# A change to a kernel

A Trainium2 kernel in raw Bass. Each change is traced through the code before it is run; then its result is given, and at the end why.

## The inputs

From the reference program:

~~~python
kernel_name = 'mk_prb_d2_jaxref_r8_999e2d'
~~~

The reference program's inputs, by name, type and shape:

~~~text
L0_attn_x: float32 [4, 512, 128]
L0_attn_Wq: float32 [128, 128]
L0_attn_Wk: float32 [128, 128]
L0_attn_Wv: float32 [128, 128]
L0_attn_Wo: float32 [128, 128]
L0_attn_bo: float32 [128]
L0_ffn_w_gate: int32 [384, 128]
L0_ffn_w_up: int32 [384, 128]
L0_ffn_w_down: int32 [128, 384]
L1_attn_w_qkv: float32 [3072, 128]
L1_attn_w_out: float32 [128, 1024]
L1_attn_b_out: float32 [128]
L1_ffn_g1: float32 [128]
L1_ffn_g2: float32 [128]
L1_ffn_w_down: float32 [128, 64]
L1_ffn_wq: float32 [64, 64]
L1_ffn_wk: float32 [64, 64]
L1_ffn_wv: float32 [64, 64]
L1_ffn_w_up: float32 [64, 128]
L1_ffn_router_w: float32 [128, 8]
L1_ffn_w1: float32 [8, 128, 256]
L1_ffn_w2: float32 [8, 256, 128]
L1_ffn_w3: float32 [8, 128, 256]
~~~

## The kernel

This version passes the check below. Parts that the changes do not touch are left out, as marked.

~~~python
from contextlib import ExitStack
import concourse.bass as bass
from concourse import mybir
import numpy as np
F32 = mybir.dt.float32
BF16 = mybir.dt.bfloat16
I32 = mybir.dt.int32
U32 = mybir.dt.uint32
ALU = mybir.AluOpType
ACT = mybir.ActivationFunctionType
AX = mybir.AxisListType
P = 128
BATCH, N, D = 4, 512, 128
T = N // P
H = 16
HD0, HD1, HDH = 8, 4, 64
HIDDEN = 384
FC0 = HIDDEN // P
EXPERTS, F = 8, 256
FC1 = F // P
BLOCK = 16
LEVELS = 4
LN_EPS, RMS_EPS, H_EPS = 1e-5, 1e-5, 1e-8
W_SCALE = 1.0 / 127.0
NEG = -1e30
R, C = 2, H // 2
G, GH = 4, 4
SLOT = 64
MROW = 48
Q_PARTS = (0, 1, 2, 0, 1, 0)
K_PARTS = (0, 0, 0, 1, 1, 2)
XT = T + 2
UNITS = G * XT // 2
SOFT = GH * T
P_RING = 4
L0_AT = 5
OT_AT = 5
MT_AT = 3
LEAD = (G, 2)
BESIDE = {
    "start": [("hidden", 0, 0), ("hidden", 0, 1)],
    "xnT": [("hidden", 1, 0), ("hidden", 1, 1)],
    "rope": [("output", 0), ("hidden", 2, 0), ("hidden", 2, 1)],
    "ffn": [("output", 1), ("hidden", 3, 0), ("hidden", 3, 1), ("output", 2), ("hidden", 4, 0), ("hidden", 4, 1),
            ("output", 3)],
    ("max", 0, 6): [("hidden", 5, 0)], ("max", 0, 12): [("hidden", 5, 1)], ("max", 0, 14): [("output", 4)],
    ("max", 1, 4): [("hidden", 6, 0)], ("max", 1, 10): [("hidden", 6, 1)], ("max", 1, 14): [("output", 5)],
    ("max", 2, 4): [("hidden", 7, 0)], ("max", 2, 10): [("hidden", 7, 1)], ("max", 2, 14): [("output", 6)],
    ("max", 3, 4): [("output", 7)],
}
EXPERT_ORDER = [item for items in BESIDE.values() for item in items]
def product_plan():
    plans = {}
    state = {}
    def begin(section):
        state.update(plan={}, uses=[0] * 4, signals=[0] * 4)
        plans[section] = (state["plan"], state["uses"], state["signals"])
    def use(pair, *key, signalled=True):
        state["uses"][pair] += 1
        state["signals"][pair] += signalled
        state["plan"][key] = (pair, state["uses"][pair], state["signals"][pair])
    def expert(kind, e, fc=0):
        if kind == "hidden":
            use(1 + fc % 2, "ehid", e, fc)
        else:
            use(3, "ey", e)
    def beside(on, place):
        for item in BESIDE.get(place, []) if on else []:
            expert(*item)
    def attention(a, on):
        lead = LEAD[a]
        def maxima(g, i):
            use(0, "smax", a, g, i)
            if g and i == MT_AT:
                use(3, "mT", a, g - 1)
        for g in range(lead):
            for i in range(SOFT):
                maxima(g, i)
                if a == 0:
                    beside(on, ("max", g, i))
        if lead == G:
            use(3, "mT", a, G - 1)
        for g in range(G):
            for i in range(SOFT):
                use(1, "st", a, g, i)
                if i == 0:
                    use(2, "oT", a, g, signalled=False)
                if g + lead < G:
                    maxima(g + lead, i)
                if lead < G and g + lead == G and i == MT_AT:
                    use(3, "mT", a, G - 1)
                if g and i == OT_AT:
                    use(3, "o", a, g - 1)
        use(3, "o", a, G - 1)
        use(3, "aoT", a)
    def head(on):
        beside(on, "start")
        use(3, "xnT")
        beside(on, "xnT")
        use(0, "rope", 0)
        use(1, "rope", 1)
        use(3, "v0")
        beside(on, "rope")
        for f in range(FC0):
            use((0, 3)[f % 2], "ffn", f)
        beside(on, "ffn")
        attention(0, on)
        use(2, "out0")
# ... lines 109 to 115 left out
    def rest():
        use(3, "xn1T")
        use(3, "hT")
        use(0, "c")
        use(1, "rope", 2)
        use(0, "v1")
        project(0)
        for u in range(UNITS + 2):
            if u < UNITS:
                use(u % 2, "hs", u)
                if u % 3 == 2 and u // 3 + 1 < G:
                    project(u // 3 + 1)
            if u >= 2 and (u - 2) % 3 == 0:
                use(2, "hy", (u - 2) // 3, signalled=False)
        use(3, "asum")
        for t in range(T):
            for half in range(2):
                use(3, "spread", t, half)
        use(2, "hout")
        attention(1, False)
        use(2, "up1")
        use(3, "tT")
        use(3, "logit")
# ... lines 139 to 148 left out
PLANS = product_plan()
class Batch:
    def __init__(self, section, reg, ahead):
        self.section, self.reg, self.ahead = section, reg, ahead
    def count(self, per_batch, k):
        k += per_batch * self.ahead
        return k if self.section != "body" else self.reg * per_batch + k
    def plan_count(self, kind, pair, k):
        first, body = PLANS["first"][kind][pair], PLANS["body"][kind][pair]
        if self.section == "first":
            return k
        if self.section == "last":
            return first + (BATCH - 1) * body + k
        return self.reg * body + (first + k)
RINGS = {"smax", "st", "oT", "o", "mT", "hqk", "hv", "spread", "ey"}
def ring_before(plan):
    reader = {"smax": "dve", "mT": "dve", "o": "dve", "spread": "dve", "ey": "dve", "st": "act", "oT": "act",
              "hqk": "act", "hv": "act"}
    last, found = {}, {}
    for key, (pair, _, _) in plan.items():
        before = last.get(pair)
        found[key] = before is not None and reader.get(key[0], 0) == reader.get(before[0], 1)
        last[pair] = key
    return found
LAST_KIND = {section: ring_before(plan[0]) for section, plan in PLANS.items()}
def build(nc, dram, out):
    ctx = ExitStack()
    with ctx:
        def sb(name, shape, dt=F32):
            return ctx.enter_context(nc.sbuf_tensor(name, shape, dt))
        psum = ctx.enter_context(nc.psum_tensor("psum", [P, 8, N], F32))
        primed = []
        def sem(name, per_batch=0, prime=False):
            s = ctx.enter_context(nc.semaphore(name))
            if prime:
                primed.append(s)
            return s, per_batch, int(prime)
        w = {name: sb("w_" + name, shape) for name, shape in RESIDENT.items()}
        w_f = {name: sb("f_" + name, [P, HIDDEN]) for name in ("gate", "up", "down")}
        zeros = sb("zeros", [P, N], BF16)
        scratch = sb("scratch", [P, 24])
        ident_b = sb("ident_b", [P, P], BF16)
        hidden = sb("hidden", [P, 2, P], BF16)
        x_sb = sb("x_sb", [P, T, D])
        xn = sb("xn", [P, T, D])
        xnT = sb("xnT", [P, N])
# ... lines 195 to 197 left out
        hT = sb("hT", [P, N])
# ... lines 199 to 204 left out
        rot = sb("rot", [P, 4, N])
# ... lines 206 to 208 left out
        maxima = sb("maxima", [P, 2, SOFT])
# ... lines 210 to 216 left out
        aoT = sb("aoT", [P, N])
# ... lines 218 to 228 left out
        wide = sb("wide", [P, 8, N])
# ... lines 230 to 237 left out
        top_f = sb("top_f", [P, T, 2])
        route = sb("route", [P, 6, T, EXPERTS])
        route_s = sb("route_s", [P, 4, T])
        filled = [sem(f"filled_{i}", prime=True) for i in range(4)]
        drained = [sem(f"drained_{i}", prime=True) for i in range(4)]
        setup_pool = sem("setup_pool")
        setup_dve = sem("setup_dve")
        in_first = sem("in_first")
# ... lines 246 to 281 left out
        def nth(s, b, k):
            assert k + s[2] > 0
            return s[0], b.count(s[1], k + s[2])
        def fill(b, *key):
            pair, _, signal = PLANS[b.section][0][key]
            return filled[pair][0], b.plan_count(2, pair, signal + 1)
        def drain(b, *key):
            pair, use, _ = PLANS[b.section][0][key]
            return drained[pair][0], b.plan_count(1, pair, use + 1)
        def room(b, *key):
            pair, use, _ = PLANS[b.section][0][key]
            held = 2 if key[0] in RINGS and use > 1 and LAST_KIND[b.section][key] else 1
            return drained[pair][0], b.plan_count(1, pair, use - held + 1)
        def ends(b, *key):
            return filled[PLANS[b.section][0][key][0]][0], 1
        def frees(b, *key):
            return drained[PLANS[b.section][0][key][0]][0], 1
        def bank(b, *key):
            pair, use, _ = PLANS[b.section][0][key]
            return 2 * pair + (use % 2 if key[0] in RINGS else 0)
        def batches(engine, first, body, last):
            first(Batch("first", 0, 0), None)
            with engine.Fori(0, BATCH - 1) as reg:
                body(Batch("body", reg, 0))
                first(Batch("body", reg, 1), Batch("body", reg, 0))
            body(Batch("last", 0, BATCH - 1))
            last(Batch("last", 0, BATCH - 1))
        def beside(moe, place, do):
            for item in BESIDE.get(place, []) if moe else []:
                do(moe, *item)
        def apart(dve, at):
            dve.memset(scratch[:, at:at + 1], 0.0)
# ... lines 314 to 353 left out
            def attention(b, a):
                sp.wait_ge(*nth(pv_done, b, a * G * SOFT))
                stack(b, a)
                for g in range(G):
                    maxima_rows(b, a, g)
# ... lines 359 to 362 left out
            def head(b, moe):
                attention(b, 0)
                if moe:
                    store(moe, drain(moe, "ey", EXPERTS - 1))
            def rest(b):
                if b.section == "body":
                    sp.wait_ge(*nth(stats_done, b, 4 * T))
                    load_x(Batch(b.section, b.reg, b.ahead + 1))
                attention(b, 1)
# ... lines 372 to 395 left out
            def head(b, moe):
                pool.wait_ge(*nth(stats_done, b, 2 * T))
                inverse_root(b, 0, mv[:, :, 1], 0)
                pool.wait_ge(*nth(xn_done, b, T))
                pool.tensor_tensor(x_sb[:, :, :], x_sb[:, :, :],
                                   w["bo"][:, :].unsqueeze(1).to_broadcast([P, T, D]), ALU.add)\
                    .then_inc(xb_done[0], 1)
# ... lines 403 to 451 left out
        def _(act):
# ... lines 453 to 455 left out
            for name in REST:
                act.dma_start(w[name][:], dram[name]).then_inc(in_rest[0], 16)
            act.wait_ge(in_first[0], 16 * len(FIRST))
            act.wait_ge(setup_pool[0], SETUP_POOL)
            def split(b, k, src, side):
                act.wait_ge(*nth(rot_done, b, k + 1))
                if k < 2:
                    act.wait_ge(*nth(stack_in[1], b, 0))
                else:
                    act.wait_ge(*nth(stack_in[0], b, 16 * STACK_DMAS[0]))
                act.activation(parts[:, side, 0, :], src, ACT.Copy).then_inc(hi_done[0], 1)
                act.wait_ge(*nth(rem_done, b, k + 1))
                act.activation(parts[:, side, 1, :], src, ACT.Copy).then_inc(mid_done[0], 1)
            def attention(b, a):
                for g in range(G):
                    for i in range(SOFT):
                        n = (a * G + g) * SOFT + i
                        width = N - (i % T) * P
                        act.wait_ge(*fill(b, "st", a, g, i))
                        act.wait_ge(*nth(pv_done, b, max(n - P_RING + 1, 0)))
                        act.activation(probs[:, n % P_RING, 0:width], psum[:, bank(b, "st", a, g, i), 0:width],
                                       ACT.Exp, scale=(1.0 / HD0, 1.0 / HD1 ** 0.5)[a])\
                            .then_inc(*frees(b, "st", a, g, i))
                        if i == OT_AT - 3 and g:
                            output(b, a, g - 1)
                output(b, a, G - 1)
                act.wait_ge(*fill(b, "aoT", a))
                act.activation(aoT[:, :], psum[:, bank(b, "aoT", a), :], ACT.Copy).then_inc(*frees(b, "aoT", a))
            def output(b, a, g):
                act.wait_ge(*nth(pv_done, b, (a * G + g + 1) * SOFT))
                if g:
                    act.wait_ge(*fill(b, "o", a, g - 1))
                act.activation(o_sb[:, :], psum[:, bank(b, "oT", a, g), :], ACT.Copy).then_inc(*frees(b, "oT", a, g))
            def expert(b, kind, e, fc=0):
                if kind == "output":
                    return
                n = e * FC1 + fc
                act.wait_ge(*fill(b, "ehid", e, fc))
                if e:
                    act.wait_ge(*drain(b, "ehid", e - 1, fc))
                act.activation(esilu[fc], psum[:, bank(b, "ehid", e, fc), :], ACT.Silu)\
                    .then_inc(esilu_done[0], 1)
            def head(b, moe):
                beside(moe, "start", expert)
                act.wait_ge(*fill(b, "xnT"))
                act.activation(xnT[:, :], psum[:, bank(b, "xnT"), :], ACT.Copy).then_inc(*frees(b, "xnT"))
                beside(moe, "xnT", expert)
                split(b, 0, rot[:, 0, :], 0)
                act.wait_ge(*fill(b, "v0"))
                act.activation(v_aug[:, :, :, 0:HD0],
                               psum[:, bank(b, "v0"), :].rearrange("p (t h d) -> p t h d", t=T, h=H), ACT.Copy)\
                    .then_inc(*frees(b, "v0"))
                split(b, 1, rot[:, 2, :], 1)
                beside(moe, "rope", expert)
                for f in range(FC0):
                    act.wait_ge(*fill(b, "ffn", f))
                    if f >= 2:
                        act.wait_ge(*drain(b, "ffn", f - 2))
                    act.activation(silu[f % 2], psum[:, bank(b, "ffn", f), :], ACT.Silu, scale=W_SCALE)\
                        .then_inc(silu_done[0], 1)
                beside(moe, "ffn", expert)
                for g in range(G):
                    for i in range(SOFT):
                        beside(moe, ("max", g, i), expert)
                attention(b, 0)
            def rest(b):
                act.wait_ge(*fill(b, "xn1T"))
                act.activation(xn1T[:, :], psum[:, bank(b, "xn1T"), :], ACT.Copy).then_inc(*frees(b, "xn1T"))
                act.wait_ge(in_rest[0], 16 * len(REST))
                act.wait_ge(*fill(b, "hT"))
                act.activation(hT[:, :], psum[:, bank(b, "hT"), :], ACT.Copy, scale=w["g1"][:, 0:1])\
                    .then_inc(*frees(b, "hT"))
                act.wait_ge(*fill(b, "c"))
                act.activation(cT[:, :], psum[0:64, bank(b, "c"), :], ACT.Copy).then_inc(*frees(b, "c"))
# ... lines 530 to 534 left out
                def take_projection(g):
                    for cc in range(2):
                        for side, dst in enumerate((qT, kT)):
                            for ext in range(2):
                                act.wait_ge(*fill(b, "hqk", g, cc, side, ext))
                                if g and cc == 0 and side == 0 and ext == 0:
                                    act.wait_ge(*fill(b, "hs", 3 * g - 1))
# ... lines 542 to 570 left out
            def last(b):
                for item in EXPERT_ORDER:
                    expert(b, *item)
# ... lines 574 to 580 left out
                dve.tensor_tensor(y, psum[:, bank(b, "spread", t, half), :].rearrange("p (c n) -> p c n", c=4),
                                  y, ALU.mult).then_inc(*frees(b, "spread", t, half))
        def wide_of(s):
            return s.unsqueeze(2).to_broadcast([P, T, EXPERTS])
# ... lines 585 to 592 left out
        def router_start(dve, b):
            link, steps = chain(dve, b, 0)
            dve.wait_ge(*fill(b, "logit"))
            dve.tensor_copy(logit[:, :, :], psum[:, bank(b, "logit"), 0:T * EXPERTS].rearrange(
                "p (t e) -> p t e", t=T)).then_inc(*frees(b, "logit"))
            dve.wait_ge(*drain(b, "logit"))
            apart(dve, 4)
            for t in range(T):
                link(dve.max(top[:, t, :], logit[:, t, :]), wait=t == T - 1)
            link(dve.tensor_tensor(route[:, 0, :, :], logit[:, :, :], wide_of(top[:, :, 0]), ALU.subtract))
            assert steps[0] == ROUTE_SUB
# ... lines 604 to 622 left out
        def add_expert(dve, b, e):
            dve.wait_ge(*fill(b, "ey", e))
            if e == 0:
                dve.wait_ge(*nth(acc_done, b, 1))
            else:
                dve.wait_ge(*drain(b, "ey", e - 1))
            for t in range(T):
                ins = dve.scalar_tensor_tensor(out=x1[:, t, :], in0=psum[:, bank(b, "ey", e), t * P:(t + 1) * P],
                                               scalar=route[:, 5, t, e:e + 1], in1=x1[:, t, :],
                                               op0=ALU.mult, op1=ALU.add)
            ins.then_inc(*frees(b, "ey", e))
        @block.vector
        def _(dve):
# ... lines 636 to 668 left out
            def split(b, k, i, side):
                dve.wait_ge(*nth(hi_done, b, k + 1))
                dve.tensor_tensor(rot[:, i, :], rot[:, i, :], parts[:, side, 0, :], ALU.subtract)\
                    .then_inc(rem_done[0], 1)
                dve.wait_ge(*nth(mid_done, b, k + 1))
                dve.tensor_tensor(parts[:, side, 2, :], rot[:, i, :], parts[:, side, 1, :], ALU.subtract)\
                    .then_inc(lo_done[0], 1)
            def row_maxima(b, a, g, i):
                t = i % T
                width = (t + 1) * P
                s = psum[:, bank(b, "smax", a, g, i), 0:width]
                dve.wait_ge(*fill(b, "smax", a, g, i))
                dve.tensor_reduce(maxima[:, g % 2, i:i + 1], s, AX.X, ALU.max)\
                    .then_inc(*frees(b, "smax", a, g, i))
            def negate_maxima(b, a, g):
                src = psum[0:SOFT, bank(b, "mT", a, g), 0:P]
                dve.wait_ge(*fill(b, "mT", a, g))
                if g >= 2:
                    dve.wait_ge(*nth(m_in[g - 2], b, M_DMAS * 16 * (a + 1)))
                dve.tensor_scalar(m_hi[:, g % 2, :], src, -1.0, None, ALU.mult).then_inc(m_hi_done[0], 1)
                dve.wait_ge(*nth(m_hi_done, b, a * G + g + 1))
                dve.scalar_tensor_tensor(out=m_lo[:, g % 2, :], in0=src, scalar=-1.0, in1=m_hi[:, g % 2, :],
                                         op0=ALU.mult, op1=ALU.subtract).then_inc(*frees(b, "mT", a, g))
            def normalise(b, a, g):
                hd = (HD0, HD1)[a]
                o = psum[:, bank(b, "o", a, g), :].rearrange("p (t j d) -> p t j d", t=T, j=GH)
                dve.wait_ge(*fill(b, "o", a, g))
                dve.reciprocal(o_rc[:, g % 2, :, :], o[:, :, :, HD0]).then_inc(orc_done[0], 1)
                dve.wait_ge(*nth(orc_done, b, a * G + g + 1))
                dve.tensor_tensor(
                    ao[:, :, 0:H * hd].rearrange("p t (h d) -> p t h d", d=hd)[:, :, g * GH:(g + 1) * GH, :],
                    o[:, :, :, 0:hd], o_rc[:, g % 2, :, :].unsqueeze(3).to_broadcast([P, T, GH, hd]), ALU.mult)\
                    .then_inc(*frees(b, "o", a, g))
            def attention(b, a, moe):
                lead = LEAD[a]
                def maxima_step(g, i):
                    row_maxima(b, a, g, i)
                    if g and i == MT_AT:
                        negate_maxima(b, a, g - 1)
                for g in range(lead):
                    for i in range(SOFT):
                        maxima_step(g, i)
                        beside(moe, ("max", g, i), expert)
                if lead == G:
                    negate_maxima(b, a, G - 1)
                for g in range(G):
                    for i in range(SOFT):
                        if g + lead < G:
                            maxima_step(g + lead, i)
                        if lead < G and g + lead == G and i == MT_AT:
                            negate_maxima(b, a, G - 1)
                        if g and i == OT_AT:
                            normalise(b, a, g - 1)
                normalise(b, a, G - 1)
            def expert(b, kind, e, fc=0):
                if kind == "output":
                    add_expert(dve, b, e)
                    return
                dve.wait_ge(*nth(esilu_done, b, e * FC1 + fc + 1))
                dve.tensor_tensor(wide[:, 2 * (e % 2) + fc, :], psum[:, bank(b, "ehid", e, fc) + 1, :],
                                  esilu[fc], ALU.mult).then_inc(*frees(b, "ehid", e, fc))
            def head(b, moe):
                dve.wait_ge(*nth(x_in, b, 16))
# ... lines 732 to 745 left out
                for f in range(FC0):
                    dve.wait_ge(*nth(silu_done, b, f + 1))
                    dve.scalar_tensor_tensor(out=wide[:, L0_AT + f, :], in0=psum[:, bank(b, "ffn", f) + 1, :],
                                             scalar=W_SCALE * W_SCALE, in1=silu[f % 2],
                                             op0=ALU.mult, op1=ALU.mult).then_inc(*frees(b, "ffn", f))
                beside(moe, "ffn", expert)
                attention(b, 0, moe)
# ... lines 753 to 758 left out
            def rest(b):
# ... lines 760 to 828 left out
                dve.wait_ge(*drain(b, "up1"))
                dve.wait_ge(*fill(b, "hT"))
                square_sums(b, 1, x2)
                dve.wait_ge(*nth(rstd_done, b, 8))
# ... lines 833 to 835 left out
                router_start(dve, b)
            def last(b):
                for n, item in enumerate(EXPERT_ORDER):
                    if n == 2:
                        router_end(dve, b)
                    expert(b, *item)
            batches(dve, head, rest, last)
        @block.tensor
        def _(pe):
            ident = w["ident"][:, :]
            used = {"first": [], "body": [], "last": []}
            def product(b, *key):
                used[b.section].append(key)
                pe.wait_ge(*room(b, *key))
                return bank(b, *key)
            def turn4(b, key, src, ready, n0, parts_of=P):
                k = product(b, *key)
                for t in range(T):
                    if ready is not None:
                        pe.wait_ge(*nth(ready, b, n0 + t + 1))
                    ins = pe.transpose(psum[0:parts_of, k, t * P:(t + 1) * P], src[:, t, 0:parts_of], ident)
                ins.then_inc(*ends(b, *key))
            def scores_q(b, a, g, i):
                r, cc, t = i // (SOFT // R), i // T % (GH // R), i % T
                c = g * GH // R + cc
                k = product(b, "smax", a, g, i)
                pe.matmul(psum[:, k, 0:(t + 1) * P], qs[:, C * r + c, t * P:(t + 1) * P],
                          ks[:, c, 0:(t + 1) * P], start=True, stop=True)
                pe.matmul(psum[:, k, t * P:(t + 1) * P], ident_b[:, :], hidden[:, 0, :], start=False, stop=True,
                          skip_group_check=True).then_inc(*ends(b, "smax", a, g, i))
            def turn_maxima(b, a, g):
                k = product(b, "mT", a, g)
                pe.wait_ge(*drain(b, "smax", a, g, SOFT - 1))
                pe.transpose(psum[0:SOFT, k, 0:P], maxima[:, g % 2, :], ident).then_inc(*ends(b, "mT", a, g))
            def scores_k(b, a, g, i):
                j, kb = i // T, i % T
                h = g * GH + j
                k = product(b, "st", a, g, i)
                if i == 0:
                    pe.wait_ge(*nth(m_in[g], b, 16 * M_DMAS * (a + 1)))
                pe.matmul(psum[:, k, 0:N - kb * P], ks[:, h // R, kb * P:(kb + 1) * P],
                          qs[:, C * (h % R) + h // R, kb * P:N], start=True, stop=True)
                pe.matmul(psum[:, k, 0:P], ident_b[:, :], hidden[:, 1, :], start=False, stop=True,
                          skip_group_check=True).then_inc(*ends(b, "st", a, g, i))
            def weigh(b, a, g, i):
                j, kb = i // T, i % T
                n = (a * G + g) * SOFT + i
                k = bank(b, "oT", a, g)
                pe.wait_ge(*drain(b, "st", a, g, i))
                pe.matmul(psum[32 * j:32 * j + 32, k, kb * P:N], v_aug[:, kb, g * GH + j, :],
                          probs[:, n % P_RING, 0:N - kb * P], start=(kb == 0), stop=(kb == T - 1),
                          skip_group_check=True).then_inc(pv_done[0], 1)
            def turn_output(b, a, g):
                k = product(b, "o", a, g)
                pe.wait_ge(*drain(b, "oT", a, g))
                for t in range(T):
                    ins = pe.transpose(psum[:, k, t * P:(t + 1) * P], o_sb[:, t * P:(t + 1) * P], ident)
                ins.then_inc(*ends(b, "o", a, g))
            def attention(b, a, moe):
                lead = LEAD[a]
                def maxima_step(g, i):
                    scores_q(b, a, g, i)
                    if g and i == MT_AT:
                        turn_maxima(b, a, g - 1)
                pe.wait_ge(*nth(stack_in[a], b, 16 * STACK_DMAS[a]))
                for g in range(lead):
                    for i in range(SOFT):
                        maxima_step(g, i)
                        beside(moe, ("max", g, i), expert)
                if lead == G:
                    turn_maxima(b, a, G - 1)
                for g in range(G):
                    for i in range(SOFT):
                        scores_k(b, a, g, i)
                        if i == 0:
                            product(b, "oT", a, g)
                        if i >= 2:
                            weigh(b, a, g, i - 2)
                        if g + lead < G:
                            maxima_step(g + lead, i)
                        if lead < G and g + lead == G and i == MT_AT:
                            turn_maxima(b, a, G - 1)
                        if g and i == OT_AT:
                            turn_output(b, a, g - 1)
                    weigh(b, a, g, SOFT - 2)
                    weigh(b, a, g, SOFT - 1)
                turn_output(b, a, G - 1)
                k = product(b, "aoT", a)
                pe.wait_ge(*drain(b, "o", a, G - 1))
                for t in range(T):
                    ins = pe.transpose(psum[:, k, t * P:(t + 1) * P], ao[:, t, :], ident)
                ins.then_inc(*ends(b, "aoT", a))
            def expert(b, kind, e, fc=0):
                if kind == "hidden":
                    k = product(b, "ehid", e, fc)
                    for i, name in enumerate(("w1", "w3")):
                        ins = pe.matmul(psum[:, k + i, :], w[name][:, e, fc * P:(fc + 1) * P], hT[:, :],
                                        start=True, stop=True)
                    ins.then_inc(*ends(b, "ehid", e, fc))
                    return
                k = product(b, "ey", e)
                for fc in range(FC1):
                    pe.wait_ge(*drain(b, "ehid", e, fc))
                for t in range(T):
                    for fc in range(FC1):
                        ins = pe.matmul(psum[:, k, t * P:(t + 1) * P],
                                        wide[:, 2 * (e % 2) + fc, t * P:(t + 1) * P],
                                        w["w2"][:, e * FC1 + fc, :], start=(t == 0 and fc == 0),
                                        stop=(fc == FC1 - 1), skip_group_check=True)
                ins.then_inc(*ends(b, "ey", e))
            pe.wait_ge(in_first[0], 16 * len(FIRST))
            pe.wait_ge(setup_pool[0], SETUP_POOL)
            pe.wait_ge(setup_dve[0], SETUP_DVE)
            def head(b, moe):
                beside(moe, "start", expert)
                turn4(b, ("xnT",), xn, xn_done, 0)
                beside(moe, "xnT", expert)
                pe.wait_ge(*drain(b, "xnT"))
                for k in range(2):
                    bk = product(b, "rope", k)
                    for swap in range(2):
                        ins = pe.matmul(psum[:, bk + swap, :], w["qk0"][:, 2 * k + swap, :], xnT[:, :],
                                        start=True, stop=True)
                    ins.then_inc(*ends(b, "rope", k))
                bk = product(b, "v0")
                for t in range(T):
                    ins = pe.matmul(psum[:, bk, t * P:(t + 1) * P], xnT[:, t * P:(t + 1) * P], w["v0"][:, :],
                                    start=True, stop=True)
                ins.then_inc(*ends(b, "v0"))
                beside(moe, "rope", expert)
                for f in range(FC0):
                    bk = product(b, "ffn", f)
                    for k, name in enumerate(("gate", "up")):
                        ins = pe.matmul(psum[:, bk + k, :], w_f[name][:, f * P:(f + 1) * P], xnT[:, :],
                                        start=True, stop=True)
                    ins.then_inc(*ends(b, "ffn", f))
                beside(moe, "ffn", expert)
                attention(b, 0, moe)
                bk = product(b, "out0")
                pe.wait_ge(*drain(b, "aoT", 0))
                pe.wait_ge(*drain(b, "ffn", FC0 - 1))
                for t in range(T):
                    pe.matmul(psum[:, bk, t * P:(t + 1) * P], aoT[:, t * P:(t + 1) * P], w["o0"][:, :],
                              start=(t == 0), stop=False, skip_group_check=True)
                    for f in range(FC0):
                        ins = pe.matmul(psum[:, bk, t * P:(t + 1) * P], wide[:, L0_AT + f, t * P:(t + 1) * P],
                                        w_f["down"][:, f * P:(f + 1) * P], start=False, stop=(f == FC0 - 1),
                                        skip_group_check=True)
                ins.then_inc(*ends(b, "out0"))
            def rest(b):
                pe.wait_ge(in_rest[0], 16 * len(REST))
                turn4(b, ("xn1T",), xn1, xn1_done, 0)
                turn4(b, ("hT",), xn, h_done, 0)
# ... lines 989 to 1116 left out
            def last(b):
                for item in EXPERT_ORDER:
                    expert(b, *item)
# ... lines 1120 to 1123 left out
M_DMAS = 2 * R
STACK_DMAS = (2 * 6 * R + R, 2 * 6 * R + R + 2 * R)
COARSE_STEPS = LEVELS * 4
ROUTE_SUB = T + 1
ROUTE_STEPS = 2 * T + 12
SETUP_DVE = 2 + R + 4
SETUP_POOL = 7
RESIDENT = {
# ... lines 1132 to 1138 left out
FIRST = ["qk0", "ident", "v0", "gate", "up", "rope0", "o0", "down", "bo", "neg_half", "eps"]
REST = [k for k in RESIDENT if k not in FIRST]
# ... lines 1141 to 1149 left out
def constants():
# ... lines 1151 to 1155 left out
    c["halves"] = np.tile((0.5 ** np.arange(LEVELS + 1)).astype(np.float32), (P, 1))
# ... lines 1157 to 1169 left out
    c["numbers"] = np.tile(np.arange(EXPERTS, dtype=np.float32), (P, 1))
    return c
def swapped(order):
    return order ^ 1
def kernel(**inputs):
# ... lines 1175 to 1178 left out
    def chunks(m):
        return m.reshape(-1, P, m.shape[1]).transpose(1, 0, 2)
# ... lines 1181 to 1201 left out
    for name, v in arrays.items():
        v = np.ascontiguousarray(v)
        sent[f"in_{name}"] = v
        dram[name] = nc.dram_tensor(f"in_{name}", v.shape, mybir.dt.from_np(v.dtype), kind="ExternalInput").ap()
    out = nc.dram_tensor("out", (BATCH, N, D), F32, kind="ExternalOutput").ap()
# ... lines 1207 to 1209 left out
~~~

## The check

Each version is built for the chip and then run in the instruction-level simulator with its race detector on. The run must end, and the outputs must be finite and agree with the reference within bounds. A version can fail by a data race, a semaphore race, a deadlock, NaN or inf, wrong values, a read of memory that it has not written, or a refusal by the build. The simulator fills memory that was never written with NaN and refuses most reads of bytes that still belong to an earlier tile.

## Change 1, to the kernel above

~~~diff
--- before.py
+++ after.py
@@ -34,75 +34,96 @@
 SOFT = GH * T
 P_RING = 4
 L0_AT = 5
-OT_AT = 5
+OT_AT = 6
 MT_AT = 3
-LEAD = (G, 2)
-BESIDE = {
-    "start": [("hidden", 0, 0), ("hidden", 0, 1)],
-    "xnT": [("hidden", 1, 0), ("hidden", 1, 1)],
-    "rope": [("output", 0), ("hidden", 2, 0), ("hidden", 2, 1)],
-    "ffn": [("output", 1), ("hidden", 3, 0), ("hidden", 3, 1), ("output", 2), ("hidden", 4, 0), ("hidden", 4, 1),
-            ("output", 3)],
-    ("max", 0, 6): [("hidden", 5, 0)], ("max", 0, 12): [("hidden", 5, 1)], ("max", 0, 14): [("output", 4)],
-    ("max", 1, 4): [("hidden", 6, 0)], ("max", 1, 10): [("hidden", 6, 1)], ("max", 1, 14): [("output", 5)],
-    ("max", 2, 4): [("hidden", 7, 0)], ("max", 2, 10): [("hidden", 7, 1)], ("max", 2, 14): [("output", 6)],
-    ("max", 3, 4): [("output", 7)],
-}
+LAG = 2
+LEAD = (G, 1)
+MAX_FROM = 5
+BANK, PLACES = 4, 12
+def sharing(place):
+    return [BANK + 2 * place, BANK + 2 * place + 1] if place < BANK else [(place - BANK) // 2]
+ATTENTION_BANKS = (((0, 1, 2, 3), (4, 5), (6, 7), 3), ((3, 4, 5), (6,), (7,), 7))
+def beside_places():
+    def hidden(e, fc):
+        return [("hidden", e, fc, k) for k in range(2)]
+    def output(e, tiles=range(T)):
+        return [("output", e, t) for t in tiles]
+    def both(e):
+        return hidden(e, 0) + output(e - 1, (0, 1)) + hidden(e, 1) + output(e - 1, (2, 3))
+    places = {
+        "start": hidden(0, 0) + hidden(0, 1),
+        "xnT": hidden(1, 0) + hidden(1, 1),
+        "rope": output(0) + hidden(2, 0) + hidden(2, 1),
+        "ffn": output(1) + hidden(3, 0) + hidden(3, 1) + output(2) + hidden(4, 0) + hidden(4, 1)
+        + output(3),
+    }
+    pieces = sum((both(e) for e in range(MAX_FROM, EXPERTS)), []) + output(EXPERTS - 1)
+    assert 2 * len(pieces) <= G * SOFT
+    for k, piece in enumerate(pieces):
+        places["max", 2 * k + 1] = [piece]
+    return places
+BESIDE = beside_places()
 EXPERT_ORDER = [item for items in BESIDE.values() for item in items]
 def product_plan():
     plans = {}
     state = {}
     def begin(section):
-        state.update(plan={}, uses=[0] * 4, signals=[0] * 4)
+        state.update(plan={}, uses=[0] * PLACES, signals=[0] * PLACES, order=[])
         plans[section] = (state["plan"], state["uses"], state["signals"])
-    def use(pair, *key, signalled=True):
-        state["uses"][pair] += 1
-        state["signals"][pair] += signalled
-        state["plan"][key] = (pair, state["uses"][pair], state["signals"][pair])
-    def expert(kind, e, fc=0):
-        if kind == "hidden":
-            use(1 + fc % 2, "ehid", e, fc)
-        else:
-            use(3, "ey", e)
+    def use(place, *key, signalled=True):
+        order = state["order"]
+        since = order[len(order) - order[::-1].index(place):] if place in order else order
+        shared = {o: state["uses"][o] for o in sharing(place) if o in since or place not in order}
+        state["uses"][place] += 1
+        state["signals"][place] += signalled
+        order.append(place)
+        state["plan"][key] = (place, state["uses"][place], state["signals"][place], shared)
+    def expert(kind, e, *piece):
+        if kind == "hidden" and piece[1] == 0:
+            use(1 + piece[0] if e < MAX_FROM else 2, "ehid", e, piece[0])
+        if kind == "output" and piece[0] == 0:
+            use(BANK + 6 + e % 2, "ey", e)
     def beside(on, place):
         for item in BESIDE.get(place, []) if on else []:
             expert(*item)
     def attention(a, on):
         lead = LEAD[a]
-        def maxima(g, i):
-            use(0, "smax", a, g, i)
+        st, o_t, o, m_t = ATTENTION_BANKS[a]
+        def maxima(n):
+            g, i = divmod(n, SOFT)
+            use(BANK + n % 3, "smax", a, g, i)
             if g and i == MT_AT:
-                use(3, "mT", a, g - 1)
-        for g in range(lead):
-            for i in range(SOFT):
-                maxima(g, i)
-                if a == 0:
-                    beside(on, ("max", g, i))
+                use(BANK + m_t, "mT", a, g - 1)
+        for n in range(lead * SOFT):
+            maxima(n)
+            if a == 0:
+                beside(on, ("max", n))
         if lead == G:
-            use(3, "mT", a, G - 1)
-        for g in range(G):
-            for i in range(SOFT):
-                use(1, "st", a, g, i)
-                if i == 0:
-                    use(2, "oT", a, g, signalled=False)
-                if g + lead < G:
-                    maxima(g + lead, i)
-                if lead < G and g + lead == G and i == MT_AT:
-                    use(3, "mT", a, G - 1)
-                if g and i == OT_AT:
-                    use(3, "o", a, g - 1)
-        use(3, "o", a, G - 1)
-        use(3, "aoT", a)
+            use(BANK + m_t, "mT", a, G - 1)
+        for n in range(G * SOFT + LAG):
+            g, i = divmod(n, SOFT)
+            if g < G:
+                use(BANK + st[n % len(st)], "st", a, g, i)
+            if i == LAG and g < G:
+                use(BANK + o_t[g % len(o_t)], "oT", a, g, signalled=False)
+            if g + lead < G:
+                maxima(n + lead * SOFT)
+            if lead < G and g + lead == G and i == MT_AT:
+                use(BANK + m_t, "mT", a, G - 1)
+            if g and i == OT_AT:
+                use(BANK + o[(g - 1) % len(o)], "o", a, g - 1)
+        use(BANK + o[(G - 1) % len(o)], "o", a, G - 1)
+        use(BANK + o[0], "aoT", a)
     def head(on):
         beside(on, "start")
-        use(3, "xnT")
+        use(BANK + 0, "xnT")
         beside(on, "xnT")
-        use(0, "rope", 0)
-        use(1, "rope", 1)
-        use(3, "v0")
+        use(3, "rope", 0)
+        use(BANK + 1, "v0")
+        use(0, "rope", 1)
         beside(on, "rope")
         for f in range(FC0):
-            use((0, 3)[f % 2], "ffn", f)
+            use((3, 0)[f % 2], "ffn", f)
         beside(on, "ffn")
         attention(0, on)
         use(2, "out0")
@@ -153,19 +174,18 @@
     def count(self, per_batch, k):
         k += per_batch * self.ahead
         return k if self.section != "body" else self.reg * per_batch + k
-    def plan_count(self, kind, pair, k):
-        first, body = PLANS["first"][kind][pair], PLANS["body"][kind][pair]
+    def plan_count(self, kind, place, k):
+        first, body = PLANS["first"][kind][place], PLANS["body"][kind][place]
         if self.section == "first":
             return k
         if self.section == "last":
             return first + (BATCH - 1) * body + k
         return self.reg * body + (first + k)
-RINGS = {"smax", "st", "oT", "o", "mT", "hqk", "hv", "spread", "ey"}
+RINGS = {"hqk", "hv", "spread"}
 def ring_before(plan):
-    reader = {"smax": "dve", "mT": "dve", "o": "dve", "spread": "dve", "ey": "dve", "st": "act", "oT": "act",
-              "hqk": "act", "hv": "act"}
+    reader = {"spread": "dve", "hqk": "act", "hv": "act"}
     last, found = {}, {}
-    for key, (pair, _, _) in plan.items():
+    for key, (pair, *_) in plan.items():
         before = last.get(pair)
         found[key] = before is not None and reader.get(key[0], 0) == reader.get(before[0], 1)
         last[pair] = key
@@ -186,7 +206,7 @@
         w = {name: sb("w_" + name, shape) for name, shape in RESIDENT.items()}
         w_f = {name: sb("f_" + name, [P, HIDDEN]) for name in ("gate", "up", "down")}
         zeros = sb("zeros", [P, N], BF16)
-        scratch = sb("scratch", [P, 24])
+        scratch = sb("scratch", [P, 40])
         ident_b = sb("ident_b", [P, P], BF16)
         hidden = sb("hidden", [P, 2, P], BF16)
         x_sb = sb("x_sb", [P, T, D])
@@ -238,8 +258,8 @@
         top_f = sb("top_f", [P, T, 2])
         route = sb("route", [P, 6, T, EXPERTS])
         route_s = sb("route_s", [P, 4, T])
-        filled = [sem(f"filled_{i}", prime=True) for i in range(4)]
-        drained = [sem(f"drained_{i}", prime=True) for i in range(4)]
+        filled = [sem(f"filled_{i}", prime=True) for i in range(PLACES)]
+        drained = [sem(f"drained_{i}", prime=True) for i in range(PLACES)]
         setup_pool = sem("setup_pool")
         setup_dve = sem("setup_dve")
         in_first = sem("in_first")
@@ -283,22 +303,25 @@
             assert k + s[2] > 0
             return s[0], b.count(s[1], k + s[2])
         def fill(b, *key):
-            pair, _, signal = PLANS[b.section][0][key]
-            return filled[pair][0], b.plan_count(2, pair, signal + 1)
+            place, _, signal, _ = PLANS[b.section][0][key]
+            return filled[place][0], b.plan_count(2, place, signal + 1)
         def drain(b, *key):
-            pair, use, _ = PLANS[b.section][0][key]
-            return drained[pair][0], b.plan_count(1, pair, use + 1)
+            place, use, _, _ = PLANS[b.section][0][key]
+            return drained[place][0], b.plan_count(1, place, use + 1)
         def room(b, *key):
-            pair, use, _ = PLANS[b.section][0][key]
+            place, use, _, shared = PLANS[b.section][0][key]
             held = 2 if key[0] in RINGS and use > 1 and LAST_KIND[b.section][key] else 1
-            return drained[pair][0], b.plan_count(1, pair, use - held + 1)
+            return [(drained[place][0], b.plan_count(1, place, use - held + 1))] + \
+                [(drained[o][0], b.plan_count(1, o, n + 1)) for o, n in shared.items()]
         def ends(b, *key):
             return filled[PLANS[b.section][0][key][0]][0], 1
         def frees(b, *key):
             return drained[PLANS[b.section][0][key][0]][0], 1
         def bank(b, *key):
-            pair, use, _ = PLANS[b.section][0][key]
-            return 2 * pair + (use % 2 if key[0] in RINGS else 0)
+            place, use, _, _ = PLANS[b.section][0][key]
+            if place >= BANK:
+                return place - BANK
+            return 2 * place + (use % 2 if key[0] in RINGS else 0)
         def batches(engine, first, body, last):
             first(Batch("first", 0, 0), None)
             with engine.Fori(0, BATCH - 1) as reg:
@@ -476,7 +499,7 @@
                         act.activation(probs[:, n % P_RING, 0:width], psum[:, bank(b, "st", a, g, i), 0:width],
                                        ACT.Exp, scale=(1.0 / HD0, 1.0 / HD1 ** 0.5)[a])\
                             .then_inc(*frees(b, "st", a, g, i))
-                        if i == OT_AT - 3 and g:
+                        if i == LAG and g:
                             output(b, a, g - 1)
                 output(b, a, G - 1)
                 act.wait_ge(*fill(b, "aoT", a))
@@ -486,10 +509,10 @@
                 if g:
                     act.wait_ge(*fill(b, "o", a, g - 1))
                 act.activation(o_sb[:, :], psum[:, bank(b, "oT", a, g), :], ACT.Copy).then_inc(*frees(b, "oT", a, g))
-            def expert(b, kind, e, fc=0):
-                if kind == "output":
+            def expert(b, kind, e, *piece):
+                if kind == "output" or piece[1] == 0:
                     return
-                n = e * FC1 + fc
+                fc = piece[0]
                 act.wait_ge(*fill(b, "ehid", e, fc))
                 if e:
                     act.wait_ge(*drain(b, "ehid", e - 1, fc))
@@ -500,11 +523,11 @@
                 act.wait_ge(*fill(b, "xnT"))
                 act.activation(xnT[:, :], psum[:, bank(b, "xnT"), :], ACT.Copy).then_inc(*frees(b, "xnT"))
                 beside(moe, "xnT", expert)
-                split(b, 0, rot[:, 0, :], 0)
                 act.wait_ge(*fill(b, "v0"))
                 act.activation(v_aug[:, :, :, 0:HD0],
                                psum[:, bank(b, "v0"), :].rearrange("p (t h d) -> p t h d", t=T, h=H), ACT.Copy)\
                     .then_inc(*frees(b, "v0"))
+                split(b, 0, rot[:, 0, :], 0)
                 split(b, 1, rot[:, 2, :], 1)
                 beside(moe, "rope", expert)
                 for f in range(FC0):
@@ -514,9 +537,8 @@
                     act.activation(silu[f % 2], psum[:, bank(b, "ffn", f), :], ACT.Silu, scale=W_SCALE)\
                         .then_inc(silu_done[0], 1)
                 beside(moe, "ffn", expert)
-                for g in range(G):
-                    for i in range(SOFT):
-                        beside(moe, ("max", g, i), expert)
+                for n in range(G * SOFT):
+                    beside(moe, ("max", n), expert)
                 attention(b, 0)
             def rest(b):
                 act.wait_ge(*fill(b, "xn1T"))
@@ -701,28 +723,32 @@
                     .then_inc(*frees(b, "o", a, g))
             def attention(b, a, moe):
                 lead = LEAD[a]
-                def maxima_step(g, i):
+                def maxima_step(n):
+                    g, i = divmod(n, SOFT)
                     row_maxima(b, a, g, i)
                     if g and i == MT_AT:
                         negate_maxima(b, a, g - 1)
-                for g in range(lead):
-                    for i in range(SOFT):
-                        maxima_step(g, i)
-                        beside(moe, ("max", g, i), expert)
+                for n in range(lead * SOFT):
+                    maxima_step(n)
+                    beside(moe, ("max", n), expert)
                 if lead == G:
                     negate_maxima(b, a, G - 1)
-                for g in range(G):
-                    for i in range(SOFT):
-                        if g + lead < G:
-                            maxima_step(g + lead, i)
-                        if lead < G and g + lead == G and i == MT_AT:
-                            negate_maxima(b, a, G - 1)
-                        if g and i == OT_AT:
-                            normalise(b, a, g - 1)
+                for n in range(G * SOFT):
+                    g, i = divmod(n, SOFT)
+                    if g + lead < G:
+                        maxima_step(n + lead * SOFT)
+                    if lead < G and g + lead == G and i == MT_AT:
+                        negate_maxima(b, a, G - 1)
+                    if g and i == OT_AT:
+                        normalise(b, a, g - 1)
                 normalise(b, a, G - 1)
-            def expert(b, kind, e, fc=0):
+            def expert(b, kind, e, *piece):
                 if kind == "output":
-                    add_expert(dve, b, e)
+                    if piece[0] == T - 1:
+                        add_expert(dve, b, e)
+                    return
+                fc, k = piece
+                if k == 0:
                     return
                 dve.wait_ge(*nth(esilu_done, b, e * FC1 + fc + 1))
                 dve.tensor_tensor(wide[:, 2 * (e % 2) + fc, :], psum[:, bank(b, "ehid", e, fc) + 1, :],
@@ -836,7 +862,7 @@
                 router_start(dve, b)
             def last(b):
                 for n, item in enumerate(EXPERT_ORDER):
-                    if n == 2:
+                    if n == len(BESIDE["start"]):
                         router_end(dve, b)
                     expert(b, *item)
             batches(dve, head, rest, last)
@@ -846,7 +872,8 @@
             used = {"first": [], "body": [], "last": []}
             def product(b, *key):
                 used[b.section].append(key)
-                pe.wait_ge(*room(b, *key))
+                for free in room(b, *key):
+                    pe.wait_ge(*free)
                 return bank(b, *key)
             def turn4(b, key, src, ready, n0, parts_of=P):
                 k = product(b, *key)
@@ -893,56 +920,61 @@
                 ins.then_inc(*ends(b, "o", a, g))
             def attention(b, a, moe):
                 lead = LEAD[a]
-                def maxima_step(g, i):
+                def maxima_step(n):
+                    g, i = divmod(n, SOFT)
                     scores_q(b, a, g, i)
                     if g and i == MT_AT:
                         turn_maxima(b, a, g - 1)
                 pe.wait_ge(*nth(stack_in[a], b, 16 * STACK_DMAS[a]))
-                for g in range(lead):
-                    for i in range(SOFT):
-                        maxima_step(g, i)
-                        beside(moe, ("max", g, i), expert)
+                for n in range(lead * SOFT):
+                    maxima_step(n)
+                    beside(moe, ("max", n), expert)
                 if lead == G:
                     turn_maxima(b, a, G - 1)
-                for g in range(G):
-                    for i in range(SOFT):
+                for n in range(G * SOFT + LAG):
+                    g, i = divmod(n, SOFT)
+                    if g < G:
                         scores_k(b, a, g, i)
-                        if i == 0:
-                            product(b, "oT", a, g)
-                        if i >= 2:
-                            weigh(b, a, g, i - 2)
-                        if g + lead < G:
-                            maxima_step(g + lead, i)
-                        if lead < G and g + lead == G and i == MT_AT:
-                            turn_maxima(b, a, G - 1)
-                        if g and i == OT_AT:
-                            turn_output(b, a, g - 1)
-                    weigh(b, a, g, SOFT - 2)
-                    weigh(b, a, g, SOFT - 1)
+                    if i == LAG and g < G:
+                        product(b, "oT", a, g)
+                    if n >= LAG:
+                        weigh(b, a, *divmod(n - LAG, SOFT))
+                    if g + lead < G:
+                        maxima_step(n + lead * SOFT)
+                    if lead < G and g + lead == G and i == MT_AT:
+                        turn_maxima(b, a, G - 1)
+                    if g and i == OT_AT:
+                        turn_output(b, a, g - 1)
                 turn_output(b, a, G - 1)
                 k = product(b, "aoT", a)
                 pe.wait_ge(*drain(b, "o", a, G - 1))
                 for t in range(T):
                     ins = pe.transpose(psum[:, k, t * P:(t + 1) * P], ao[:, t, :], ident)
                 ins.then_inc(*ends(b, "aoT", a))
-            def expert(b, kind, e, fc=0):
+            def expert(b, kind, e, *piece):
                 if kind == "hidden":
-                    k = product(b, "ehid", e, fc)
-                    for i, name in enumerate(("w1", "w3")):
-                        ins = pe.matmul(psum[:, k + i, :], w[name][:, e, fc * P:(fc + 1) * P], hT[:, :],
-                                        start=True, stop=True)
-                    ins.then_inc(*ends(b, "ehid", e, fc))
+                    fc, i = piece
+                    k = bank(b, "ehid", e, fc)
+                    if i == 0:
+                        product(b, "ehid", e, fc)
+                    ins = pe.matmul(psum[:, k + i, :], w[("w1", "w3")[i]][:, e, fc * P:(fc + 1) * P], hT[:, :],
+                                    start=True, stop=True)
+                    if i == 1:
+                        ins.then_inc(*ends(b, "ehid", e, fc))
                     return
-                k = product(b, "ey", e)
+                t = piece[0]
+                k = bank(b, "ey", e)
+                if t == 0:
+                    product(b, "ey", e)
+                    for fc in range(FC1):
+                        pe.wait_ge(*drain(b, "ehid", e, fc))
                 for fc in range(FC1):
-                    pe.wait_ge(*drain(b, "ehid", e, fc))
-                for t in range(T):
-                    for fc in range(FC1):
-                        ins = pe.matmul(psum[:, k, t * P:(t + 1) * P],
-                                        wide[:, 2 * (e % 2) + fc, t * P:(t + 1) * P],
-                                        w["w2"][:, e * FC1 + fc, :], start=(t == 0 and fc == 0),
-                                        stop=(fc == FC1 - 1), skip_group_check=True)
-                ins.then_inc(*ends(b, "ey", e))
+                    ins = pe.matmul(psum[:, k, t * P:(t + 1) * P],
+                                    wide[:, 2 * (e % 2) + fc, t * P:(t + 1) * P],
+                                    w["w2"][:, e * FC1 + fc, :], start=(t == 0 and fc == 0),
+                                    stop=(fc == FC1 - 1), skip_group_check=True)
+                if t == T - 1:
+                    ins.then_inc(*ends(b, "ey", e))
             pe.wait_ge(in_first[0], 16 * len(FIRST))
             pe.wait_ge(setup_pool[0], SETUP_POOL)
             pe.wait_ge(setup_dve[0], SETUP_DVE)
@@ -951,17 +983,19 @@
                 turn4(b, ("xnT",), xn, xn_done, 0)
                 beside(moe, "xnT", expert)
                 pe.wait_ge(*drain(b, "xnT"))
-                for k in range(2):
+                def rope(k):
                     bk = product(b, "rope", k)
                     for swap in range(2):
                         ins = pe.matmul(psum[:, bk + swap, :], w["qk0"][:, 2 * k + swap, :], xnT[:, :],
                                         start=True, stop=True)
                     ins.then_inc(*ends(b, "rope", k))
+                rope(0)
                 bk = product(b, "v0")
                 for t in range(T):
                     ins = pe.matmul(psum[:, bk, t * P:(t + 1) * P], xnT[:, t * P:(t + 1) * P], w["v0"][:, :],
                                     start=True, stop=True)
                 ins.then_inc(*ends(b, "v0"))
+                rope(1)
                 beside(moe, "rope", expert)
                 for f in range(FC0):
                     bk = product(b, "ffn", f)
~~~

### Trace

1. Diff in order.
 - `OT_AT` 5→6; `LEAD` (G, 2)→(G, 1); new `LAG = 2`, `MAX_FROM = 5`, `BANK`, `PLACES`, `sharing`, `ATTENTION_BANKS`. `BESIDE` becomes expert pieces.
 - `product_plan`: places 0–3 are bank pairs, 4–11 single banks; a `shared` map per use. Attention is placed by flat `n`; the head puts "v0" between the ropes.
 - `RINGS` keeps "hqk", "hv", "spread"; `scratch` 24→40 columns; `filled`/`drained` 4→12 each.
 - `fill`, `drain`, `room`, `bank` unpack four fields; `room` returns a list of waits.
 - ACT: `output` at `i == LAG`; experts by piece; v0 evacuated before `split(b, 0, ...)`.
 - DVE: flat maxima loop; `add_expert` on the last tile; `router_end` at `len(BESIDE["start"])`.
 - PE: `product` loops over waits; attention and experts by piece; `rope(0)`, v0, `rope(1)`.

2. Do place aliases get ordered? Place 0 covers banks 0 and 1; `sharing(0)` = [4, 5], and `sharing(4)` = [0]. In the head, "xnT" takes place 4 (bank 0), rope 0 place 3 (banks 6, 7), "v0" place 5 (bank 1), rope 1 place 0 (banks 0, 1). At rope 1 in "first", place 0 is absent from `order`, so `shared` = {4: 1, 5: 1}, and the waits are `drained[4] >= 2`, `drained[5] >= 2` counting the primed 1. ACT frees both. A first use in a later section takes the prior totals through `plan_count`. On a later use, an alias missing from `since` was already waited on by an earlier use of that place. Aliasing closes.

3. Could the v0 reorder block? `rope(1)` needs v0 drained. ACT now takes `fill(b, "v0")` before `split(b, 0, ...)`, and PE issues v0 without rope 1, so no cycle forms. The DVE rope lines are left out here.

4. Are pieces counted once per product? "ehid" is planned at `piece[1] == 0`, and PE calls `product` at `i == 0`, signalling at `i == 1`; ACT and DVE return on the zero piece. "ey" is planned at t 0, signalled at t 3, read by `add_expert` at `T - 1`. One use, one fill, one drain each. For e = 5 both halves use place 2; half 1 waits for half 0's drain, which DVE gives after ACT's silu of the earlier piece. The first "max" pieces sit at n = 1, 3, 5. With 3 × 8 + 4 = 28 pieces, the last is at n = 55, below 64.

5. Does an expert write a `wide` slot still being read? `wide[:, 2 * (e % 2) + fc, :]` for e = 6 reuses e = 4's slot. `output(4)` tiles precede `hidden(6, ...)` on PE, and the Trainium skill's TensorE page says matmuls start and complete in program order, so the fill of "ehid" 6 follows those reads. That closes it. The "ey" banks 6 and 7 differ from the smax banks 0–2, mT bank 3 and late ehid banks 4, 5.

6. Attention a = 0, lead 4. The first loop runs n = 0..63; `turn_maxima(0)` comes at n = 19, (1) at 35, (2) at 51, then `if lead == G` gives (3). All four exist before `scores_k(b, 0, 0, 0)`. At n = 2 `product(b, "oT", 0, 0)` precedes `weigh(0, 0)`; at n = 17 `weigh(0, 15)`; at n = 18 ACT's `output(0)` needs `pv_done` 16, already issued; at n = 22 `turn_output(0)`. The tail n = 64, 65 has g = 4, weighing (3, 14) and (3, 15). Plan order agrees with PE order. Nothing blocks.

7. Attention a = 1, lead 1. PE lines: `for n in range(lead * SOFT): maxima_step(n)` runs n = 0..15. In `maxima_step`, `g, i = divmod(n, SOFT)` gives g = 0 throughout, and `if g and i == MT_AT: turn_maxima(b, a, g - 1)` never fires. `if lead == G` is 1 == 4, false. So no maxima of a = 1 have been turned when the second loop begins.

8. At n = 0, `scores_k(b, 1, 0, 0)` issues first. With `i == 0` it does `pe.wait_ge(*nth(m_in[g], b, 16 * M_DMAS * (a + 1)))`: `M_DMAS = 2 * R` = 4, so `m_in[0]` must reach 128 within this batch. Where is `turn_maxima(b, 1, 0)`? It is in `maxima_step(n + 16)` when that divmod gives (1, 3), at n = 3, behind this wait in the same PE stream.

9. Can `m_in[0]` reach 128 otherwise? The a = 0 share is 64, since DVE's own check reads `M_DMAS * 16 * (a + 1)`. The second 64 belongs to SP's `maxima_rows(b, 1, 0)`, whose body is left out. Its data are `m_hi`/`m_lo`, written only in `negate_maxima(b, 1, 0)`, after `dve.wait_ge(*fill(b, "mT", 1, 0))`. DVE calls that from `maxima_step` at (1, 3) too, and the fill comes from PE's transpose behind the wait. With the rows ordered after their producer, the cycle is PE wait → SP rows → DVE negate → PE transpose → the same PE wait. Before the change, lead 2 put (1, 3) at n = 19 of the first loop, ahead of `scores_k`.

10. Could the cycle be avoided for later groups or batches? The first batch's a = 1 already meets it, and no engine holds a substitute transpose. Group 1 has the same shape: its wait is at n = 16, its transpose at n = 19. SP sending rows without any wait would instead race with DVE's writes; the printed part of `attention` does not show that, but ordered rows are what the a = 0 path needs too.

11. Remaining places. `scratch` gains 16 columns, equal to the 16 added primed semaphores; the priming lines are left out. It adds 64 bytes per partition. Semaphores grow by 16 against the 256 on the core, of which some are reserved; the total is not printed. `len(BESIDE["start"])` is 4, covering both hidden products of expert 0, so `router_end` still precedes the first `add_expert`.

12. Weighing: aliasing, piece counts and the a = 0 schedule close. The decisive item is lead 1 for a = 1, where PE waits on `m_in[0]` before issuing the transpose that feeds it, on every schedule. No build refusal shows in the printed lines. The forecast is a hang in the first batch's second attention.

Verdict before the run: it deadlocks (chance of passing: 4 in 100).

### Result

The version deadlocked.

~~~text
DeadlockException: Deadlock detected!
simulate(): machine quiescent with 11 timeline(s) still parked — deadlock:
  Core 0: PE waits for SP, SP waits for ACT, ACT waits for PE.
  The program has branches, so an instruction said to be still to come may never run.
  Core 0: PE is stuck at I-6083 (Matmult, kernel.py:903): m_in0 (Sem146) is 64 and must be >= 128. SP I-167 (DMACopy, kernel.py:373) would add 16, but SP is stuck at it; 11 more instructions would add to it.
  Core 0: SP is stuck at I-167 (DMACopy, kernel.py:373): drained_11 (Sem123) is 3 and must be >= 4. ACT I-1547 (Activation, kernel.py:506) would add 1, but comes 182 instructions after I-9239, where ACT is stuck; 27 more instructions would add to it.
  Core 0: ACT is stuck at I-9239 (FusedRegOps, just before kernel.py:499): filled_7 (Sem107) is 21 and must be >= 22. PE I-6084 (Matmult, kernel.py:905) would add 1, but comes 1 instruction after I-6083, where PE is stuck; 63 more instructions would add to it.
  Core 0: DVE is stuck at I-3226 (TensorReduce, kernel.py:703): filled_5 (Sem105) is 44 and must be >= 45. PE I-6006 (Matmult, kernel.py:891) adds 1 on each pass of its 
~~~

## Trying a fix

Steps 7 to 9 found it: PE waits for `m_in0` 128 before issuing `turn_maxima(b, 1, 0)`. SP's `drained_11` 4 is that `mT`'s drain; DVE's `filled_5` 45 is smax n = 16. `LEAD` 1 is at fault; restoring 2 issues each transpose before its scores.

~~~diff
--- before.py
+++ after.py
@@ -38,5 +38,5 @@
 MT_AT = 3
 LAG = 2
-LEAD = (G, 1)
+LEAD = (G, 2)
 MAX_FROM = 5
 BANK, PLACES = 4, 12
~~~

With lead 2 the a = 1 transposes come at n = 19 of the first loop, then n = 3, 19 and 35 of the second, before the waits at n = 0, 16, 32 and 48. Plan, PE and DVE read the same `LEAD`. On bank 7 the order becomes mT 2, o 0, mT 3, o 1, each drained by DVE before the next. The expert pieces of later batches, not reached by the failed run, are the main remaining risk. Chance of passing: 85 in 100.

The patched version passed the check.

The pass confirms that one restored value, `LEAD = (G, 2)`, ends the cycle in every batch, and that the expert pieces of the later batches pass as well; the patched version was not run on a chip. It cures the fault, since each transpose now precedes the wait that needs its result. It gives up the shorter lead: 32 maxima steps instead of 16 come before the first `scores_k` of attention 1. Places, pieces and `LAG` stay. The printed code shows no second place to mend.

## Why change 1 failed

The rule comes from the code: PE issues in order, so it cannot wait for data that need its own later instruction. With `MT_AT` = 3 in the following group, a group's transpose needs a lead of more than one group; the lead of two protected these lines before the change. The Trainium skill's page "Debugging Trainium Hangs" lists unsatisfiable waits, so a chip would hang too (not run).

The trace in hindsight. The forecast was right; steps 7 and 8 decided it and hold. Step 9's link through SP rested on the left-out body of `maxima_rows`, and it said so; the message settles it, with SP itself stuck behind the drain of "mT". The message names ACT for `drained_11` because ACT's later copy of "aoT" adds to the same semaphore; the fourth count that SP waits for is DVE's, from `negate_maxima(b, 1, 0)`. Step 9 follows DVE to the "mT" fill; the message shows it parked before that, at the TensorReduce, also behind PE. Step 10's alternative of SP sending rows without a wait is ruled out by I-167. Its group 1 numbers, wait at 16 and transpose at 19, hold, though the failed run never got there. Step 3 left the DVE rope lines open; the failed run got past the first head, and the patched version past all of them.

To carry over. When a change shortens how far one stage runs ahead of the next on the same in-order engine, find the trip that issues each producer and check that it comes before the consumer's wait, for the first group and a later one.
